# A change to a kernel

A Trainium2 kernel in Tile. Each change is traced through the code before it is run; then its result is given, and at the end why.

## The reference

~~~python
import numpy as np
import jax
import jax.numpy as jnp
def _softmax(x, axis=-1):
    return jax.nn.softmax(x, axis=axis)
def _gelu(x):
    return jax.nn.gelu(x, approximate=True)
def _silu(x):
    return jax.nn.silu(x)
def _sigmoid(x):
    return jax.nn.sigmoid(x)
def _layernorm(x, axis=-1, eps=1e-05):
    m = jnp.mean(x, axis=axis, keepdims=True)
    v = jnp.var(x, axis=axis, keepdims=True)
    return (x - m) / jnp.sqrt(v + eps)
def _scatter_add(tgt, idx, src, axis=0):
    return tgt.at[idx].add(src)
def _segment_sum(src, seg, n):
    return jax.ops.segment_sum(src, seg, n)
kernel_name = 'mk_gnn_preln_d1_gnn_r8_0cdbfd'
def setup_inputs(seed: int=0):
    np.random.seed(seed)
    _w = jnp.asarray
    def _rec_inputs():
        import jax
        import jax.numpy as jnp
        _gk = jax.random.key(seed)
        x = -0.0008691 + 1 * jax.random.normal(jax.random.fold_in(_gk, 1), (6250, 128), jnp.float32)
        _s = jax.random.randint(jax.random.fold_in(_gk, 2), (100000,), 0, 6250, jnp.int32)
        _d = jax.random.randint(jax.random.fold_in(_gk, 3), (100000,), 0, 6250, jnp.int32)
        _loop = jnp.arange(6250, dtype=jnp.int32)
        src = jnp.concatenate([_s, _d, _loop])
        dst = jnp.concatenate([_d, _s, _loop])
        _o = jnp.argsort(dst, stable=True)
        src = src[_o]
        dst = dst[_o]
        return (x, src, dst)
    x, src, dst = _rec_inputs()
    def _L0_gnn_setup():
        import jax, jax.numpy as jnp
        import numpy as np
        N_NODES = 1250
        N_EDGES = 80000
        IN_CH = 128
        OUT_CH = 128
        key = jax.random.key(seed)
        k1, k2, k3, k4 = jax.random.split(key, 4)
        x = jax.random.normal(k1, (N_NODES, IN_CH), dtype=jnp.float32)
        edge_index = jax.random.randint(k2, (2, N_EDGES), 0, N_NODES, dtype=jnp.int64)
        bound = 1.0 / np.sqrt(2 * IN_CH)
        W = jax.random.uniform(k3, (OUT_CH, 2 * IN_CH), dtype=jnp.float32, minval=-bound, maxval=bound)
        b = jax.random.uniform(k4, (OUT_CH,), dtype=jnp.float32, minval=-bound, maxval=bound)
        return {'x': x, 'W': W, 'b': b, 'edge_index': edge_index}
    _L0_gnn_all = _L0_gnn_setup()
    _L0_gnn_in = {k: v for k, v in _L0_gnn_all.items() if k in ('W', 'b')}
    del _L0_gnn_all
    return {'x': x, 'src': src, 'dst': dst, 'L0_gnn_W': _L0_gnn_in['W'], 'L0_gnn_b': _L0_gnn_in['b']}
def reference(x, src, dst, L0_gnn_W, L0_gnn_b):
    import jax
    import jax.numpy as jnp
    def _L0_gnn_ref(x, W, b, edge_index):
        import jax, jax.numpy as jnp
        import numpy as np
        N_NODES = 1250
        N_EDGES = 80000
        IN_CH = 128
        OUT_CH = 128
        src, dst = (edge_index[0], edge_index[1])
        x_i = x[dst]
        x_j = x[src]
        feat = jnp.concatenate([x_i, x_j - x_i], axis=-1)
        msg = feat @ W.T + b
        out = jax.ops.segment_max(msg, dst, num_segments=x.shape[0])
        return jnp.where(jnp.isfinite(out), out, 0.0)
    edge_index = jnp.stack([src, dst])
    h = jnp.maximum(_layernorm(x, axis=-1), 0.0)
    x = x + _L0_gnn_ref(h, L0_gnn_W, L0_gnn_b, edge_index)
    return x
_drawn_inputs = setup_inputs
def setup_inputs(seed=0):
    import zlib
    import numpy as np
    out = dict(_drawn_inputs(seed))
    spreads = {}
    factors = {}
    for name, (base, spread) in spreads.items():
        noise = np.random.default_rng([zlib.crc32(name.encode()), seed]).standard_normal(out[name].shape)
        drawn = base * np.exp(spread * noise) if base else spread * noise
        out[name] = jnp.asarray(drawn.astype(out[name].dtype))
    for name, factor in factors.items():
        out[name] = (out[name] * factor).astype(out[name].dtype)
    return out
~~~

## The kernel

This version passes the check below. Parts that the changes do not touch are left out, as marked.

~~~python
import math
from contextlib import ExitStack
import concourse.bass as bass
import concourse.tile as tile
from concourse import mybir
from concourse.masks import make_identity
F32 = mybir.dt.float32
F32R = mybir.dt.float32r
F16 = mybir.dt.float16
BF16 = mybir.dt.bfloat16
I32 = mybir.dt.int32
I16 = mybir.dt.int16
# ... lines 13 to 15 left out
DRAM = bass.MemoryType.DRAM
P = 128
FMAX = float.fromhex("0x1.fffffep+127")
FMAXR = float.fromhex("0x1.ffep+127")
VMAX = 1.0e30
WMAX = 1.0e30
EPS = 1e-5
MAGIC = 12582912.0
L = 125
LD = 49
WIN = 1792
# ... lines 27 to 33 stand in the diff
MENDK = 64
U = 8
GB = 6
TL = 10
UL = 6
MID = 62
SQ = 64
WN = 14
PB = 12
DB = PB + 13
def divisor_near(n, target, most):
    return min((d for d in range(1, most + 1) if n % d == 0), key=lambda d: abs(d - target))
def gnn_kernel(tc, x, src, dst, W, b, out):
    nc = tc.nc
    N, C = x.shape
    E = src.shape[0]
    Q = N // L
    assert C == P and Q * L == N and Q <= 50 and P * LD >= N and E >= 2 * HWIN and N < 1 << DB - PB
# ... lines 52 to 58 stand in the diff
    deg = E / N
    near = [min(max(round((P * i + P / 2) / deg - WN / 2), 0), LD - WN) for i in range(NBLK)]
    DPARTS = ((0, 4, 172), (4, 8, 208), (8, 12, 236), (12, 16, 264), (16, 20, 300), (20, 24, 336), (24, 28, 368), (28, 32, 400),
              (32, LD, GR + 1))
    V = nc.vector
    G_ = nc.gpsimd
    A_ = nc.scalar
    T_ = nc.tensor
    S_ = nc.sync
    NPAD = P * LD
    def at(ap, offset, pattern):
        return bass.AP(tensor=ap.tensor, offset=ap.offset + offset, ap=pattern)
    def gather(o, table, idx):
        G_.indirect_dma_start(out=o, out_offset=None, in_=table,
                              in_offset=bass.IndirectOffsetOnAxis(ap=idx, axis=0))
    def iota(o, pattern, base, mult):
        G_.iota(o, pattern=pattern, base=base, channel_multiplier=mult, allow_small_or_imprecise_dtypes=True)
    with ExitStack() as ctx:
        const = ctx.enter_context(tc.tile_pool(name="const", bufs=1))
        dram = ctx.enter_context(tc.tile_pool(name="dram", bufs=1, space=DRAM))
# ... lines 79 to 85 stand in the diff
        ident = const.tile([P, P], F32, name="ident")
        wT = const.tile([P, 2 * C], F32, name="wT")
        bb = const.tile([L, C], F32, name="bb")
        eps = const.tile([L, 1], F32, name="eps")
        with ExitStack() as body:
            body.enter_context(tc.manual_schedule())
            keep = body.enter_context(tc.tile_pool(name="keep", bufs=1))
            identb = keep.tile([P, P], BF16, name="identb")
            Bp = keep.tile([L + 1, 2, Q, C], F32R, name="Bp")
            Sel = keep.tile([P, Q, L + 1], F16, name="Sel")
            acc = keep.tile([P, Q * (L + 1)], F32, name="acc")
            X = keep.tile([P, Q * C], F32, name="X")
            IQ = keep.tile([P, Q, NBLK], BF16, name="IQ")
# ... lines 99 to 101 left out
            TQ, TD, TV = (T3[:, i] for i in range(3))
            Vb = [keep.tile([P, 512], F16, name=f"Vb{i}") for i in range(2)]
            zero = keep.tile([P, 512], BF16, name="zero")
            ridx = keep.tile([P, GR], I32, name="ridx")
            slim = keep.tile([P, GR], F32, name="slim")
            lane_dl = keep.tile([P, NS], I32, name="lane_dl")
            badc = keep.tile([P, 32], F32, name="badc")
            ones = keep.tile([P, P], F32, name="ones")
            nbias = keep.tile([P, LD + 1], F32, name="nbias")
            ends = keep.tile([P, LD + 1], F32, name="ends")
# ... lines 112 to 115 left out
            over_ = keep.tile([P, 1], F32, name="over_")
# ... lines 117 to 123 left out
            def gather_group():
                i = state["gathered"]
                state["gathered"] = i + 1
                for j in range(U):
                    k = i * U + j
                    gather(ring(i)[:, j], Bt[:, :], ridx[:, k:k + 1])
            def stream_step():
                k = state["ran"]
                state["ran"] = k + 1
                i, j = divmod(k, U)
                G = ring(i)
                if state["prev"] is not None:
                    V.scalar_tensor_tensor(G[:, j], state["prev"], slim[:, k:k + 1], G[:, j],
                                           op0=ALU.min, op1=ALU.max)
                state["prev"] = G[:, j]
                if k == GR - 1:
                    V.tensor_tensor(mend, mend, G[:, j], ALU.max)
                    S_.dma_start(M_v[:, GR + 1], mend)
                if j == U - 1:
                    S_.dma_start(M_v[:, 1 + i * U:1 + i * U + U], G)
            with ExitStack() as pre:
                pool = pre.enter_context(tc.tile_pool(name="pre", bufs=1))
# ... lines 146 to 152 stand in the diff
                    for p0, p1, o in ((1, 113, STEP - HWIN), (113, P - 1, 113 * STEP - HWIN), (0, 1, 0),
                                      (P - 1, P, E - 2 * HWIN)):
                        e.dma_start(win0[p0:p1, c0:c0 + HWIN], at(dst, o + c0, [[STEP, p1 - p0], [1, HWIN]]))
                w_sb = pool.tile([P, 2 * C], F32, name="w_sb")
                bsrc = pool.tile([33, C], F32, name="bsrc")
                x_l = x.rearrange("(l q) c -> l q c", q=Q)
                Bt_l = Bt[:N].rearrange("(l q) c -> l q c", q=Q)
                XA_l = XA.rearrange("(l q) c -> l q c", q=Q)
                xs = X[:L].rearrange("l (q c) -> l q c", c=C)
                def load_x(q0):
                    for e, (p0, p1) in zip((S_, S_), PARTS):
                        e.dma_start(xs[p0:p1, q0:q0 + GQ], x_l[p0:p1, q0:q0 + GQ])
                load_x(0)
                S_.dma_start(w_sb, W)
                for r in (0, 32):
                    S_.dma_start(bsrc[r:r + 1], at(b, 0, [[C, 1], [1, C]]))
# ... lines 169 to 193 left out
                mrow16 = pool.tile([1, 2, L + 1], F16, name="mrow16")
# ... lines 195 to 206 left out
                KA = pool.tile([P, 64 + WIN], I16, name="KA")
                KB = pool.tile([P, 64 + WIN], I16, name="KB")
                dlc_ = pool.tile([P, 64 + WIN + 2], BF16, name="dlc_")
                dlc = dlc_[:, 64:64 + WIN]
# ... lines 211 to 226 left out
                def make_sel(q0, q1):
                    V.tensor_tensor(Sel[:, q0:q1],
                                    wmask[:, q0:q1].rearrange("k (q o) -> k q o", o=1).to_broadcast([P, q1 - q0, L + 1]),
                                    wrow.rearrange("k (o m) -> k o m", o=1).to_broadcast([P, q1 - q0, L + 1]), ALU.mult)
                make_sel(0, 30)
                warm = pool.tile([P, 1], F32, name="warm")
                A_.activation(warm, nthr2, AF.Sign)
                sums = pool.tile([P, 2], F32, name="sums")
                begin = pool.tile([P, 1], F32, name="begin")
                begin_i = pool.tile([P, 1], I32, name="begin_i")
                eq = [T3[:, i].rearrange("p l b -> p (l b)") for i in range(3)]
                junk = [t[:, 64:].bitcast(BF16) for t in (KA, KB)]
                for i in range(2):
                    A_.activation(junk[i][:, :HWIN], win0[:, i * HWIN:i * HWIN + HWIN], AF.Sign, scale=2.0, bias=nthr2,
                                  accum_out=sums[:, i:i + 1])
                A_.activation(mrow16[:, 0], mrow[:, 0], AF.Square, bias=half)
                A_.activation(mrow[:, 1], mrow[:, 0], AF.Square, scale=2.0, bias=half)
                V.scalar_tensor_tensor(begin, sums[:, 0:1], -0.5, startc, op0=ALU.mult, op1=ALU.add)
                V.scalar_tensor_tensor(begin, sums[:, 1:2], -0.5, begin, op0=ALU.mult, op1=ALU.add)
# ... lines 246 to 253 stand in the diff
                mv = pool.tile([L, Q, 2], F32, name="mv")
                rstd = pool.tile([L, Q], F32, name="rstd")
                nmr = pool.tile([L, Q], F32, name="nmr")
                def moments(q0, q1):
                    for q in range(q0, q1):
                        V.bn_stats(stats[:, q], xs[:, q])
                    for q in range(q0, q1):
                        V.bn_aggr(mv[:, q], stats[:, q])
                def scales(q0, q1):
                    r = rstd[:, q0:q1]
                    A_.activation(r, mv[:, q0:q1, 1], AF.Sqrt, bias=eps)
                    return lambda: inverse(q0, q1)
                def inverse(q0, q1):
                    r = rstd[:, q0:q1]
                    V.reciprocal(r, r)
                    V.scalar_tensor_tensor(nmr[:, q0:q1], mv[:, q0:q1, 0], -1.0, r, op0=ALU.mult, op1=ALU.mult)
# ... lines 270 to 278 left out
                p = ps_m.tile([P, 512], F32, name="pm")
# ... lines 280 to 283 left out
                scales(0, GQ)()
                V.tensor_copy(identb, ident)
                neg = pool.tile([P, P], BF16, name="neg")
                V.tensor_scalar_mul(neg, identb, -100.0)
                negb = pool.tile([P, P], BF16, name="negb")
                V.tensor_scalar_mul(negb, identb, -1.0)
                for r in range(2):
                    S_.dma_start(Bp[L:L + 1, r].bitcast(F32), at(frow, r * C, [list(frow.ap[0]), [0, Q], [1, C]]))
                S_.dma_start(M_v[:, 0], none)
                V.tensor_copy(IQ, row[:, 0, :Q].rearrange("p (q o) -> p q o", o=1).to_broadcast([P, Q, NBLK]))
                V.tensor_copy(IL, row[:, 1, :LD].rearrange("p (q o) -> p q o", o=1).to_broadcast([P, LD, NBLK]))
                for i in range(NBLK):
                    V.tensor_scalar_add(IW[:, :, i], row[:, 1, :WN], float(near[i]))
                V.tensor_scalar(nbias, row[:, 0], -2.0, -1.0, op0=ALU.mult, op1=ALU.add)
                for j, w_ in enumerate((swin, dwin)):
                    S_.dma_start(SC[j:j + 1], w_[:1, :1])
                for q0 in range(GQ, Q, GQ):
# ... lines 301 to 308 stand in the diff
                for t_, all_, last in ((cnt_x, 2 * LD - WIN, 2 * (LASTD + 1) - WIN), (dpad, LD + 1, LD + 2), (body_m, 1, 0)):
                    G_.memset(t_, float(all_))
                    G_.affine_select(out=t_, in_=t_, compare_op=ALU.not_equal, fill=float(last), base=1 - P,
                                     pattern=[[1, 1]], channel_multiplier=1)
                S_.dma_start(at(Bt, N * C, [[C, NPAD - N], [1, C]]), zero[:NPAD - N, :2 * C].bitcast(F32))
                fl = pool.tile([P, 2 * NBLK], F32, name="fl")
                fin_ = big[:, :2 * C]
                def finite(t, n_, m_, c):
                    for v, op, o in ((VMAX, ALU.is_lt, badc[:m_, c:c + 1]), (-VMAX, ALU.is_gt, badc[:m_, c + 1:c + 2])):
                        V.tensor_scalar(fin_[:m_, :n_], t, v, None, op0=op, op1=ALU.add, accum_out=o)
                        V.tensor_scalar(o, o, -1.0, float(n_), op0=ALU.mult, op1=ALU.add)
                def found():
                    V.tensor_tensor(fl[:, :1], sums[:, :1], sums[:, 1:], ALU.add)
                    V.tensor_tensor(fl[:, :1], fl[:, :1], fl[:, :1], ALU.mult)
                    V.tensor_scalar(fl[:, :1], fl[:, :1], float((2 * HWIN - 1) ** 2), None, op0=ALU.is_ge)
                    V.scalar_tensor_tensor(badc[:, 8:9], lane, 1.0, fl[:, :1], op0=ALU.is_ge, op1=ALU.mult)
# ... lines 325 to 329 left out
                def apart():
                    V.tensor_copy(bs[:, :P], spread.pop("p")[:1, :P])
                    V.tensor_tensor(bs[:, P:2 * P - 1], bs[:, 1:P], bs[:, :P - 1], ALU.subtract)
                    V.tensor_scalar(bs[:, 2 * P:3 * P - 1], bs[:, P:2 * P - 1], float(WIN), None, op0=ALU.is_ge, op1=ALU.add,
                                    accum_out=badc[:1, 9:10])
# ... lines 335 to 344 left out
                def scaled(k):
                    for j in range(2):
                        q = 2 * k + j
                        A_.activation(hs[k % 2][:, j], xs[:, q], AF.Relu, scale=rstd[:, q:q + 1], bias=nmr[:, q:q + 1])
                def turn(k):
                    pt = ps_t.tile([P, 2, P], F32, name="pt")
                    for j in range(2):
                        T_.transpose(pt[:, j, :L], hs[k % 2][:, j], ident[:L, :L])
                    A_.copy(hT[k % 2][:, :, :L], pt[:, :, :L])
                def where(k):
                    g, o = divmod(2 * k, GQ)
                    return g % 2, o
                def product(k):
                    pm = steps[k]["pm"] = ps_m.tile([P, 2, 2 * C], F32, name="pm")
                    T_.matmul(pm[:L], bsel, brow.rearrange("k (o c) -> k o c", o=1).to_broadcast([P, 2, 2 * C]),
                              start=True, stop=False)
                    for j in range(2):
                        T_.matmul(pm[:L, j], hT[k % 2][:, j, :L], wT, start=False, stop=j == 1)
                    if k + 1 < NP_:
                        scaled(k + 1)
# ... lines 365 to 370 stand in the diff
                    T_.matmul(pm[:L, :, :C], negI[:L, :L], Bp[:L, 0, 2 * k:2 * k + 2], start=False, stop=True,
                              skip_group_check=True)
                    A_.copy(stage[:, 2 + g, o:o + 2], pm[:L, :, C:])
                    A_.copy(Bp[:L, 1, 2 * k:2 * k + 2], pm[:L, :, :C])
                    if o + 2 == GQ:
                        q0 = 2 * k + 2 - GQ
# ... lines 377 to 382 stand in the diff
                    for _ in range(min(n, len(micro))):
                        micro.pop(0)()
                scaled(0)
                ln(2)
                vm = pool.tile([P, WIN], BF16, name="vm")
                q16 = pool.tile([P, WIN], BF16, name="q16")
                q2 = eq[2].bitcast(I16)
                d16 = pool.tile([P, WIN], I16, name="d16")
                s16 = pool.tile([P, WIN], I16, name="s16")
                sq = swin[:, :WIN]
                A_.activation(big, sq, AF.Identity, scale=1.0 / Q, bias=kbias)
                V.tensor_scalar(d16, dwin, nthr, None, op0=ALU.add)
                V.tensor_scalar(dlc, d16, 0.0, float(LD + 1), op0=ALU.max, op1=ALU.min)
                V.tensor_scalar(vm, big, MAGIC, -(MAGIC + L), op0=ALU.add, op1=ALU.add)
                V.scalar_tensor_tensor(q2, vm, float(-Q), sq, op0=ALU.mult, op1=ALU.add)
                V.scalar_tensor_tensor(KA[:, 64:], dlc, 64.0, q2, op0=ALU.mult, op1=ALU.add)
                A_.activation(s16, sq, AF.Identity, bias=nthr)
                ln(2)
                A_.activation(big, sq, AF.Copy, scale=float(1 << PB))
# ... lines 402 to 407 stand in the diff
                    e = eq[used["n"] % 3]
                    used["n"] += 1
                    def mm():
                        for c0 in range(0, WIN, 512):
                            c1 = min(c0 + 512, WIN)
                            T_.matmul(dup[:, c0:c1], w, e[:, c0:c1], start=first, stop=last)
                    queue.append(mm)
                    return e
                def flush(keep_):
                    while len(queue) > keep_:
                        queue.pop(0)()
                def shift(s, first=False):
                    e = count(identb, first=first)
                    i1 = KB[:, 65 - s:65 - s + WIN] if s % 2 else KA[:, 64 - s:64 - s + WIN]
# ... lines 422 to 428 stand in the diff
                    V.tensor_tensor(e, dlc, dlc_[:, 64 - SH - 1:64 - SH - 1 + WIN], ALU.is_equal)
                    flush(1)
                def outside(v):
                    e = count(neg)
                    V.tensor_scalar(e, dlc, v, None, op0=ALU.is_equal)
                    flush(1)
                def mine():
                    V.tensor_tensor(own, dlc, s16, ALU.is_equal)
                    def mm():
                        for c0 in range(0, WIN, 512):
                            c1 = min(c0 + 512, WIN)
                            T_.matmul(dup[:, c0:c1], neg, own[:, c0:c1], start=False, stop=False)
                    queue.append(mm)
                    flush(1)
                among = {i: [] for i in range(SH + 1)}
# ... lines 444 to 450 stand in the diff
                among[16] += [lambda: finite(w_sb, 2 * C, P, 18), lambda: finite(bsrc[:1], C, 1, 20)]
                among[6] += [apart]
                later = {}
                for q0, at_ in ((GQ, (1, 2, 3, 5)), (2 * GQ, (8, 10, 11, 13)), (3 * GQ, (17, 19, 20, 22)),
                                (4 * GQ, (26, 28, 29, 31))):
                    among[at_[0]].append(lambda a=q0: moments(a, a + GQ // 2))
                    among[at_[1]].append(lambda a=q0: moments(a + GQ // 2, a + GQ))
                    among[at_[2]].append(lambda a=q0: later.__setitem__(a, scales(a, a + GQ)))
                    among[at_[3]].append(lambda a=q0: later[a]())
                for i in range(1, 35):
                    among[i].append(lambda: ln(1))
                for i, lag in enumerate(lags):
                    shift(lag, i == 0)
                    for f in among[i]:
# ... lines 465 to 521 stand in the diff
                        V.tensor_scalar(mask[:, a:z], pk[:, a + s:z + s], 2 << i, None, op0=ALU.bitwise_and)
                        V.copy_predicated(pk[:, a:z], mask[:, a:z], pk[:, a + s:z + s])
                def turned(s, t, h):
                    h0, h1 = h * 32, h * 32 + 32
                    pt = ps_t.tile([P, 32, NBLK], F32, name="ptb", tag="pt")
                    for j in range(NBLK):
# ... lines 528 to 534 stand in the diff
                    p = ps_m.tile([P, 512], F32, name="pm")
                    T_.matmul(p[:, :n], identb, dlc[:, c0:c1], start=True, stop=False)
# ... lines 537 to 555 stand in the diff
                        f()
# ... lines 557 to 575 stand in the diff
                V.tensor_tensor(own_n[:, :2], own_n[:, :2], own_n[:, 2:], ALU.add)
                V.tensor_tensor(own_n[:, :1], own_n[:, :1], own_n[:, 1:2], ALU.add)
                V.tensor_tensor(badc[:, 6:7], own_n[:, :1], cnt_x, ALU.not_equal)
                dl_b = dlc.rearrange("p (b s) -> p b s", s=P)
                V.tensor_tensor(fl[:, :NBLK], dl_b[:, :, 0], IW[:, 0], ALU.is_lt)
                V.tensor_scalar_min(fl[:, NBLK:], dl_b[:, :, P - 1], float(LD))
                V.tensor_tensor(fl[:, NBLK:], fl[:, NBLK:], IW[:, WN - 1], ALU.is_gt)
                V.tensor_reduce(badc[:, 7:8], fl, axis=mybir.AxisListType.X, op=ALU.add)
                V.tensor_tensor(badc[:, 7:8], badc[:, 7:8], body_m, ALU.mult)
# ... lines 585 to 600 stand in the diff
                V.tensor_scalar(mask[:, :GR], sdl, sdl_f, None, op0=ALU.is_equal, op1=ALU.add, accum_out=heads[:, :1])
                V.scalar_tensor_tensor(heads[:, 1:], heads[:, :1], float(P), lane, op0=ALU.mult, op1=ALU.add)
                p = ps_m.tile([P, 512], F32, name="pm")
                T_.matmul(p[:P - 1, :1], ident[:, 1:], heads[:, 1:], start=True, stop=True)
                V.tensor_scalar(badc[:, 5:6], heads[:, :1], float(MENDK), None, op0=ALU.is_gt)
                V.memset(mend_i, 0)
                V.tensor_copy(mend_i[:P - 1], p[:P - 1, :1])
                S_.dma_start(bb, at(b, 0, [[0, L], [1, C]]))
            with ExitStack() as main:
                Rp = main.enter_context(tc.tile_pool(name="Rp", bufs=1))
                R = Rp.tile([P, LD, C], F32, name="R")
                mid = ExitStack()
                hot = mid.enter_context(tc.tile_pool(name="hot", bufs=1))
                ohp = mid.enter_context(tc.tile_pool(name="ohp", bufs=5))
                two = mid.enter_context(tc.tile_pool(name="two", bufs=2))
                ps_z = mid.enter_context(tc.tile_pool(name="ps_z", bufs=3, space=PSUM))
                ps_s = mid.enter_context(tc.tile_pool(name="ps_s", bufs=2, space=PSUM))
# ... lines 618 to 717 left out
                pairs = [(t, i) for t in range(NT) for i in range(0, Q, 2)]
                def one_hots(t, i):
                    n = cols[t]
                    both = []
                    for j in range(2):
                        z = ps_z.tile([P, 512], F32, name="z")
                        oh = ohp.tile([L + 1, TL * LD], F32R, name="oh")
                        T_.matmul(z[:L + 1, :n], Sel[:, i + j], Vb[t % 2][:, :n], start=True, stop=True)
                        A_.activation(oh[:, :n], z[:L + 1, :n], AF.Relu)
                        both.append(oh)
                    return both
# ... lines 729 to 735 stand in the diff
                        d, k1 = to_get.pop(0)
                        gather(R[:, d], M[:(k1 + 1) * P, :], last_e[:, d:d + 1])
                        n += 1
                def more_rows(to):
                    n = 0
                    while len(between) > fill["most"]:
                        between.pop(0)()
                    while True:
                        if state["gathered"] < NG and state["ran"] > (state["gathered"] - GB + 1) * U:
                            gather_group()
                            get_rows(2)
                            if state["gathered"] == MENDK // U + GB + 2:
                                gather(mend, M[:(MENDK + 1) * P, :], mend_i[:, 0:1])
                            continue
                        if state["ran"] < min(to, GR, state["gathered"] * U):
                            if n and between:
                                between.pop(0)()
                            stream_step()
# ... lines 754 to 764 stand in the diff
                    lo, hi = e1[:, :LD], e1[:, 1:]
                    V.tensor_tensor(has, hi, lo, ALU.is_gt)
                    V.tensor_scalar(late, hi, float(GR), None, op0=ALU.is_gt)
                    V.scalar_tensor_tensor(cross, lo, float(GR), late, op0=ALU.is_lt, op1=ALU.mult)
                    V.scalar_tensor_tensor(idx, late, -(GR - 1.0 / P), hi, op0=ALU.mult, op1=ALU.add)
                    V.tensor_scalar(hi, idx, -1.0, GR + 1.0, op0=ALU.mult, op1=ALU.add)
                    V.tensor_tensor(hi, hi, cross, ALU.mult)
                    V.tensor_tensor(idx, idx, hi, ALU.add)
                    V.scalar_tensor_tensor(idx, idx, float(P), has, op0=ALU.mult, op1=ALU.mult)
                    V.tensor_scalar(last_e, idx, lane, None, op0=ALU.add)
                def judge():
                    z = ps_z.tile([P, 512], F32, name="z")
                    T_.matmul(z[:1, :32], ones[:, :1], badc, start=True, stop=True)
                    bsum = two.tile([1, 1], F32, name="bsum", bufs=1)
                    V.tensor_reduce(bsum, z[:1, :32], axis=mybir.AxisListType.X, op=ALU.add)
                    V.tensor_copy(bad, bsum)
                for k, (t, i) in enumerate(pairs):
                    n = cols[t]
                    c0 = tiles[t][0] * LD
                    if i == 0:
                        acc2 = two.tile([P, 2, TL * LD], F32, name="acc2")
# ... lines 786 to 789 left out
                    for j in range(2):
                        for e in range(2):
                            T_.matmul(ps[:, j, :n], Bp[:, e, i + j], oh[j][:, :n], start=e == 0, stop=e == 1)
                    a = acc2[:, :, :n]
                    if i == 0:
                        o = acc[:, c0:c0 + n].rearrange("c (o n) -> c o n", o=1).to_broadcast([P, 2, n])
# ... lines 796 to 813 stand in the diff
                    if t == 4 and i == 0:
                        judge()
                more_rows(GR)
                get_rows(LD)
                xa = X[:, :LD * C].rearrange("p (d c) -> p d c", c=C)
                for d0, d1 in ((0, LASTD), (LASTD, LD)):
                    for p0, p1 in ((0, 112), (112, P if d0 == 0 else P - 1)):
                        S_.dma_start(xa[p0:p1, d0:d1], at(XA, (p0 * LD + d0) * C, [[LD * C, p1 - p0], [1, (d1 - d0) * C]]))
                mid.close()
                ps_f = main.enter_context(tc.tile_pool(name="ps_f", bufs=4, space=PSUM))
# ... lines 824 to 838 left out
        with tc.If(beyond > 0):
            with tc.tile_pool(name="any", bufs=1) as pool, tc.tile_pool(name="any2", bufs=2) as work, \
                    tc.tile_pool(name="ps_a", bufs=2, space=PSUM) as ps_a:
# ... lines 842 to 859 left out
                for n in range(Q):
# ... lines 861 to 864 left out
                    mask = work.tile([L, C], I32, name="mask")
# ... lines 866 to 888 left out
def kernel(**inputs):
# ... lines 890 to 894 left out
    for name in _INS:
        a = np.ascontiguousarray(inputs[name])
        arrays[f"in_{name}"] = a
        args.append(nc.dram_tensor(f"in_{name}", a.shape, mybir.dt.from_np(a.dtype), kind="ExternalInput").ap())
    args.append(nc.dram_tensor("out_x", inputs["x"].shape, F32, kind="ExternalOutput").ap())
# ... lines 900 to 903 left out
~~~

## The check

Each version is built for the chip and then run in the instruction-level simulator with its race detector on. The run must end, and the outputs must be finite and agree with the reference within bounds. A version can fail by a data race, a semaphore race, a deadlock, NaN or inf, wrong values, a read of memory that it has not written, or a refusal by the build. The simulator fills memory that was never written with NaN and refuses most reads of bytes that still belong to an earlier tile. Tile gives a tile its slot at its first write; tiles of one tag take their slots in the order in which the code first writes them, while other ready work may be reordered; a deadlock over slots is found when the kernel is built. The race detector takes semaphore waits and drains, with what follows from them, as order. Queue order serves between TensorE's matmuls and transposes, except in the row-tile case below; on another engine it does not order a compute instruction's write after an earlier compute instruction's read, whatever the distance. It also counts as data races, when nothing orders them, two engines on one PSUM bank and 32-partition quadrant, reads included; two matmuls from different row tiles of one tiling mode into one bank and quadrant; and two Pool instructions in which different Q7 cores both read or both write the same 16 partitions, the cores being counted from each operand's start partition. A wait on an engine's compute instruction covers its earlier compute instructions. Most reads of SBUF or PSUM bytes last written under another tensor's name are refused, padding included.

## Change 1, to the kernel above

~~~diff
--- before.py
+++ after.py
@@ -27,7 +27,7 @@
 NBLK = WIN // P
 HWIN = 1024
 SH = 41
-NS = 488
+NS = 560
 ST = 576
 OV = 136
 GR = 424
@@ -52,7 +52,7 @@
     KROW = 50
     GQ = 10
     NG = GR // U
-    assert GR % U == 0 and GR + OV <= ST and NS <= ST and 2 * WIN <= 1 << PB
+    assert GR % U == 0 and NS == GR + OV and 2 * (WIN + OV) <= 1 << PB
     STEP = round(E * LD / N)
     LASTD = N - (P - 1) * LD
     PARTS = ((0, 112), (112, L))
@@ -79,7 +79,6 @@
         Bt = dram.tile([NPAD, C], F32, name="Bt")
         XA = dram.tile([N, C], F32, name="XA")
         SC = dram.tile([2, 1], I32, name="SC")
-        LT = dram.tile([P * ST, 1], I32, name="LT")
         M = dram.tile([P * (GR + 2), C], F32, name="M")
         M_v = M.rearrange("(k p) c -> p k c", p=P)
         bad = const.tile([1, 1], I32, name="bad")
@@ -146,7 +145,9 @@
                 ps_d = pre.enter_context(tc.tile_pool(name="ps_d", bufs=1, space=PSUM))
                 ps_t = pre.enter_context(tc.tile_pool(name="ps_t", bufs=2, space=PSUM))
                 ps_m = pre.enter_context(tc.tile_pool(name="ps_m", bufs=2, space=PSUM))
-                dup = ps_d.tile([P, WIN], F32, name="dup")
+                dup_ = ps_d.tile([P, 2048], F32, name="dup")
+                dup = dup_[:, :WIN]
+                idle = dup_[:, WIN:]
                 win0 = T3.rearrange("p t b s -> p (t b s)").bitcast(I32)[:, :2 * HWIN]
                 for c0 in (0, HWIN):
                     e = S_ if c0 == 0 else A_
@@ -246,8 +247,10 @@
                 V.tensor_scalar_min(begin, begin, float(E - WIN))
                 V.tensor_copy(begin_i, begin)
                 swin = pool.tile([P, WIN + 8], I32, name="swin")
-                dwin = pool.tile([P, WIN], I32, name="dwin")
-                big = pool.tile([P, WIN], F32, name="big")
+                pk = pool.tile([P, OV + WIN], I32, name="pk")
+                dwin = pk[:, OV:]
+                big_ = pool.tile([P, OV + WIN], F32, name="big")
+                big = big_[:, :WIN]
                 gather(swin[:, :WIN], src.rearrange("(e o) -> e o", o=1), begin_i[:, 0:1])
                 gather(dwin, dst.rearrange("(e o) -> e o", o=1), begin_i[:, 0:1])
                 stats = pool.tile([L, Q, 6], F32, name="stats")
@@ -301,8 +304,17 @@
                     load_x(q0)
                 kk = pool.tile([P, NS], F32, name="kk")
                 iota(kk, [[1, NS]], 1, 0)
-                lrow = pool.tile([1, P], F32, name="lrow")
-                iota(lrow, [[ST, P]], 0, 0)
+                pads = pool.tile([P, OV], F32, name="pads")
+                iota(pads, [[2, OV]], 0, 0)
+                rows = pool.tile([1, 3, P + 2], F32, name="rows")
+                G_.memset(rows, 0.0)
+                first = pool.tile([P, OV], I32, name="first")
+                G_.memset(first, 0)
+                tick_ = pool.tile([P, 32], BF16, name="tick")
+                pos_h = pool.tile([P, 1], F32, name="pos_h")
+                obias = pool.tile([P, 1], F32, name="obias")
+                G_.memset(pos_h, 0.5)
+                G_.memset(obias, -100.5)
                 cnt_x = pool.tile([P, 1], F32, name="cnt_x")
                 dpad = pool.tile([P, 1], F32, name="dpad")
                 body_m = pool.tile([P, 1], F32, name="body_m")
@@ -365,6 +377,8 @@
                     g, o = where(k)
                     A_.copy(Bp[:L, 0, 2 * k:2 * k + 2], pm[:L, :, :C])
                     A_.copy(stage[:, g, o:o + 2], pm[:L, :, :C])
+                def add_x(q0):
+                    G_.dma_start(out=XA_l[:, q0:q0 + GQ], in_=x_l[:, q0:q0 + GQ], accum_op=ALU.add)
                 def remainder(k):
                     pm = steps[k].pop("pm")
                     g, o = where(k)
@@ -377,6 +391,8 @@
                         for to, j in ((Bt_l, g), (XA_l, 2 + g)):
                             for p0, p1 in PARTS:
                                 S_.dma_start(to[p0:p1, q0:q0 + GQ], stage[p0:p1, j])
+                        if q0 + GQ < Q:
+                            add_x(q0)
                 micro = [f for k in range(NP_) for f in (lambda k=k: turn(k), lambda k=k: product(k),
                                                          lambda k=k: remainder(k))]
                 def ln(n):
@@ -402,6 +418,17 @@
                 ln(2)
                 V.tensor_copy(dlc_[:, 64 + WIN:64 + WIN + 1], dpad)
                 V.tensor_scalar_add(q16, q2, float(-Q * L))
+                ticks = {"n": 0}
+                def keep_on(n, first=False):
+                    for i in range(n):
+                        T_.matmul(idle, identb, zero[:, :256], start=first and i == 0, stop=True, skip_group_check=True)
+                def tick(n):
+                    i = ticks["n"]
+                    ticks["n"] = i + 1
+                    V.memset(tick_[:, i:i + 1], 0.0)
+                    T_.matmul(idle[:, :1], identb, tick_[:, i:i + 1], start=False, stop=True, skip_group_check=True)
+                    keep_on(n)
+                keep_on(1, True)
                 queue = []
                 used = {"n": 0}
                 def count(w, first=False, last=False):
@@ -422,7 +449,6 @@
                     V.tensor_tensor(e, KA[:, 64:], i1, ALU.is_equal)
                     flush(1)
                 own = pool.tile([P, WIN], BF16, name="own")
-                pk = dwin
                 lags = list(range(2, SH + 1, 2)) + list(range(1, SH + 1, 2))
                 def far():
                     e = count(identb, last=True)
@@ -444,7 +470,7 @@
                 among[5] += [lambda: A_.copy(KB[:, 64:], KA[:, 63:63 + WIN])]
                 among[10] += [mine]
                 among[12] += [lambda: outside(0.0), lambda: outside(float(LD + 1))]
-                among[15] += [lambda: V.scalar_tensor_tensor(pk, dlc, float(1 << DB), big, op0=ALU.mult, op1=ALU.add)]
+                among[15] += [lambda: V.scalar_tensor_tensor(dwin, dlc, float(1 << DB), big, op0=ALU.mult, op1=ALU.add)]
                 among[4] += [sel_rows]
                 among[6] += [found]
                 among[4] += [spread_begin]
@@ -465,57 +491,60 @@
                         f()
                 far()
                 flush(0)
-                make_sel(30, Q)
                 u = swin
-                pos_h = pool.tile([P, 1], F32, name="pos_h")
                 u_mid = pool.tile([P, 1], F32, name="u_mid")
-                V.memset(u[:, :1], 0)
-                V.memset(pos_h, 0.5)
+                offs = pool.tile([P, 2], F32, name="offs")
+                listed = pool.tile([P, 2], F32, name="listed")
+                nres = pool.tile([P, 1], F32, name="nres")
                 sgn = eq[0]
                 HW = WIN // 2
-                for a in (0, HW):
-                    A_.activation(sgn[:, a:a + HW], dup[:, a:a + HW], AF.Sign, scale=-1.0, bias=pos_h)
+                val = s16.bitcast(BF16)
+                less = junk[0]
+                for i in range(2):
+                    a = i * HW
+                    A_.activation(sgn[:, a:a + HW], dup[:, a:a + HW], AF.Sign, scale=-1.0, bias=pos_h,
+                                  accum_out=listed[:, i:i + 1])
+                keep_on(20)
+                p = ps_m.tile([P, 512], F32, name="pm")
+                for i in range(2):
+                    T_.matmul(p[:1, :P], listed[:, i:i + 1], ident, start=i == 0, stop=i == 1)
                 for r in range(2):
                     S_.dma_start(Sel[KROW + r:KROW + r + 1],
                                  at(mrow16, r * (L + 1), [list(mrow16.ap[0]), [0, Q], [1, L + 1]]))
-                less = junk[0]
+                make_sel(30, 40)
                 V.tensor_tensor(less[:, 1:], d16[:, 1:], d16[:, :WIN - 1], ALU.is_lt)
                 V.memset(less[:, :1], 0.0)
+                V.tensor_scalar(rows[:, 0, :P], p[:1, :P], -0.5, 0.5 * WIN - GR, op0=ALU.mult, op1=ALU.add)
+                V.tensor_tensor_scan(rows[:, 1, 2:], rows[:, 0, :P], rows[:, 2, :P], 0.0, op0=ALU.add, op1=ALU.max)
+                del p
+                ln(2)
+                p = ps_m.tile([P, 512], F32, name="pm")
+                T_.matmul(p[:, :1], rows[:, 1, 1:P + 1], ones[:1, :1], start=True, stop=True)
+                V.scalar_tensor_tensor(val, dup, 0.0, vm, op0=ALU.is_equal, op1=ALU.mult)
+                V.tensor_copy(over_, p[:, :1])
+                del p
                 ln(6)
+                V.tensor_scalar(offs[:, :1], over_, -2.0, 2.0 * OV, op0=ALU.mult, op1=ALU.add)
+                V.tensor_scalar_mul(offs[:, 1:], over_, 2.0)
+                V.tensor_copy(u[:, :1], offs[:, :1])
+                V.tensor_tensor(nres, listed[:, :1], listed[:, 1:], ALU.add)
+                V.tensor_scalar(nres, nres, -0.5, 0.5 * WIN, op0=ALU.mult, op1=ALU.add)
+                V.tensor_tensor(nres, nres, over_, ALU.add)
                 for a in (0, HW):
                     if a:
                         V.tensor_copy(u_mid, u[:, HW:HW + 1])
                     V.tensor_tensor_scan(u[:, 1 + a:1 + a + HW], sgn[:, a:a + HW], ones[:, :1].to_broadcast([P, HW]),
-                                         u_mid if a else 0.0, op0=ALU.add, op1=ALU.add)
-                V.tensor_tensor(pk, pk, u[:, :WIN], ALU.bitwise_or)
-                nres = pool.tile([P, 1], F32, name="nres")
-                V.tensor_scalar(nres, u[:, WIN:WIN + 1], -0.5, float(WIN), op0=ALU.mult, op1=ALU.add)
-                rows = pool.tile([1, 5, P + 2], F32, name="rows")
-                cols_ = pool.tile([P, 2], I32, name="cols_")
-                def spread_a():
-                    p = ps_m.tile([P, 512], F32, name="pm")
-                    T_.matmul(p[:1, :P], nres, ident, start=True, stop=True)
-                    V.tensor_scalar_add(rows[:, 0, :P], p[:1, :P], -float(GR))
-                    V.memset(rows[:, 1], 0.0)
-                    V.memset(rows[:, 4], 0.0)
-                    V.tensor_tensor_scan(rows[:, 1, 2:], rows[:, 0, :P], rows[:, 4, :P], 0.0, op0=ALU.add, op1=ALU.max)
-                    V.tensor_tensor(rows[:, 2, :P], lrow, rows[:, 1, 1:P + 1], ALU.subtract)
-                    V.scalar_tensor_tensor(rows[:, 3, :P], lrow, float(GR - ST), rows[:, 1, :P], op0=ALU.add,
-                                           op1=ALU.subtract)
-                    V.tensor_scalar_max(rows[:, 3, :P], rows[:, 3, :P], 0.0)
-                def spread_b():
-                    p = ps_m.tile([P, 512], F32, name="pm")
-                    for j, r in enumerate((2, 3, 1)):
-                        o = 1 if r == 1 else 0
-                        T_.matmul(p[:, j:j + 1], rows[:, r, o:o + P], ones[:1, :1], start=True, stop=True)
-                    V.tensor_copy(cols_, p[:, :2])
-                    V.tensor_copy(over_, p[:, 2:3])
-                mask = big.bitcast(I32)
+                                         u_mid if a else offs[:, :1], op0=ALU.add, op1=ALU.add)
+                    if not a:
+                        V.tensor_scalar(pk[:, :OV], pads, offs[:, 1:], 0.0, op0=ALU.subtract, op1=ALU.max)
+                V.tensor_tensor(dwin, dwin, u[:, :WIN], ALU.bitwise_or)
+                make_sel(40, Q)
+                mask = big_.bitcast(I32)
                 def pass_(i):
                     s = 1 << i
-                    parts = ((0, WIN - s),)
+                    parts = ((0, OV + WIN - s),)
                     if s == 512:
-                        parts = ((0, NS), (1024, min(1024 + NS, WIN - s)))
+                        parts = ((0, NS), (1024, min(1024 + NS, OV + WIN - s)))
                     elif s == 1024:
                         parts = ((0, NS),)
                     for a, z in parts:
@@ -528,7 +557,6 @@
                         T_.matmul(pt[:, :, j], s[:, j * P:(j + 1) * P], identb[:, h0:h1], start=True, stop=True)
                     A_.copy(t[:, h0:h1], pt)
                 own_n = pool.tile([P, 4], F32, name="own_n")
-                obias = pool.tile([P, 1], F32, name="obias")
                 def own_last(j):
                     c0, c1 = j * 512, min(j * 512 + 512, WIN)
                     n = c1 - c0
@@ -537,19 +565,18 @@
                     T_.matmul(p[:, :n], negb, dlc_[:, 65 + c0:65 + c1], start=False, stop=False)
                     T_.matmul(p[:, :n], neg, own[:, c0:c1], start=False, stop=True)
                     A_.activation(junk[1][:, c0:c1], p[:, :n], AF.Sign, scale=-1.0, bias=obias, accum_out=own_n[:, j:j + 1])
-                V.memset(obias, -100.5)
                 rest = {i: [] for i in range(12)}
-                for i in range(9):
-                    rest[i].append(lambda i=i: ln(4 if i < 8 else len(micro)))
-                rest[0].append(spread_a)
-                rest[2].append(spread_b)
+                for i in range(8):
+                    rest[i].append(lambda i=i: ln(4 if i < 7 else len(micro)))
                 for h in range(4):
-                    rest[4 + h].append(lambda h=h: turned(q16, TQ, h))
-                    rest[5 + h].append(lambda h=h: turned(dlc, TD, h))
-                rest[6].append(lambda: own_last(0))
-                rest[7].append(lambda: own_last(1))
-                rest[8].append(lambda: own_last(2))
-                rest[8].append(lambda: own_last(3))
+                    rest[3 + h].append(lambda h=h: turned(q16, TQ, h))
+                    rest[4 + h].append(lambda h=h: turned(dlc, TD, h))
+                    rest[5 + h].append(lambda h=h: turned(val, TV, h))
+                for i, j in ((6, 0), (7, 1), (8, 2), (8, 3)):
+                    rest[i].append(lambda j=j: own_last(j))
+                rest[8].append(lambda: A_.activation(junk[1], less, AF.Copy, accum_out=badc[:, 0:1]))
+                for i in (7, 8, 9, 10):
+                    rest[i].append(lambda: tick(8))
                 for i in range(11):
                     pass_(i)
                     for f in rest[i]:
@@ -557,19 +584,26 @@
                 tail_ = mask[:, :NS]
                 V.tensor_scalar(tail_, kk, nres, float(63 << DB), op0=ALU.is_gt, op1=ALU.mult)
                 V.tensor_tensor(pk[:, :NS], pk[:, :NS], tail_, ALU.bitwise_or)
-                S_.dma_start(LT.rearrange("(p s) o -> p (s o)", p=P), pk[:, :ST])
-                part = u[:, :GR]
-                first = u[:, GR:GR + OV]
-                gather(part, LT[:, :], cols_[:, 0:1])
-                gather(first, LT[:, :], cols_[:, 1:2])
-                val = s16.bitcast(BF16)
-                V.scalar_tensor_tensor(val, dup, 0.0, vm, op0=ALU.is_equal, op1=ALU.mult)
-                for h in range(4):
-                    turned(val, TV, h)
-                A_.activation(junk[1], less, AF.Copy, accum_out=badc[:, 0:1])
+                for p0, p1 in ((1, 113), (113, P)):
+                    S_.dma_start(first[p0:p1], pk[p0 - 1:p1 - 1, GR:GR + OV])
+                part = pk[:, :GR]
                 V.tensor_scalar(lane_dl, pk[:, :NS], DB, None, op0=ALU.logical_shift_right)
-                moved = u[:, GR + OV:GR + 2 * OV]
+                moved = u[:, :OV]
                 V.tensor_scalar(moved, kk[:, :OV], over_, None, op0=ALU.is_le)
+                V.scalar_tensor_tensor(lane_dl[:, :OV], moved, 0.0, lane_dl[:, :OV], op0=ALU.is_equal, op1=ALU.mult)
+                tick(8)
+                V.copy_predicated(part[:, :OV], moved, first)
+                V.tensor_scalar(ridx, part, PB, (1 << DB - PB) - 1, op0=ALU.logical_shift_right, op1=ALU.bitwise_and)
+                for _ in range(GB):
+                    gather_group()
+                add_x(Q - GQ)
+                sdl = u[:, OV:GR + OV]
+                V.tensor_scalar(sdl, part, DB, None, op0=ALU.logical_shift_right)
+                V.scalar_tensor_tensor(sdl[:, :OV], moved, 64.0, sdl[:, :OV], op0=ALU.mult, op1=ALU.add)
+                s = slim[:, 1:]
+                V.tensor_tensor(s, sdl[:, 1:], sdl[:, :GR - 1], ALU.is_equal)
+                V.tensor_scalar(s, s, -0.5, FMAX, op0=ALU.add, op1=ALU.mult)
+                tick(8)
                 V.tensor_scalar(badc[:, 2:3], nres, float(NS), None, op0=ALU.is_gt)
                 V.tensor_scalar(badc[:1, 3:4], rows[:, 1, P + 1:P + 2], 0.0, None, op0=ALU.is_gt)
                 V.tensor_scalar(badc[:, 4:5], over_, float(OV), None, op0=ALU.is_gt)
@@ -585,16 +619,7 @@
                 for v, op, o in ((VMAX, ALU.is_lt, badc[:L, 16:17]), (-VMAX, ALU.is_gt, badc[:L, 17:18])):
                     V.tensor_scalar(fin_[:L, :Q], mv[:, :, 1], v, None, op0=op, op1=ALU.add, accum_out=o)
                     V.tensor_scalar(o, o, -1.0, float(Q), op0=ALU.mult, op1=ALU.add)
-                V.copy_predicated(part[:, :OV], moved, first)
-                V.tensor_scalar(ridx, part, PB, (1 << DB - PB) - 1, op0=ALU.logical_shift_right, op1=ALU.bitwise_and)
-                for _ in range(GB):
-                    gather_group()
-                sdl = u[:, GR + 2 * OV:2 * GR + 2 * OV]
-                V.tensor_scalar(sdl, part, DB, None, op0=ALU.logical_shift_right)
-                V.scalar_tensor_tensor(sdl[:, :OV], moved, 64.0, sdl[:, :OV], op0=ALU.mult, op1=ALU.add)
-                s = slim[:, 1:]
-                V.tensor_tensor(s, sdl[:, 1:], sdl[:, :GR - 1], ALU.is_equal)
-                V.tensor_scalar(s, s, -0.5, FMAX, op0=ALU.add, op1=ALU.mult)
+                tick(8)
                 sdl_f = pool.tile([P, 1], F32, name="sdl_f")
                 heads = pool.tile([P, 2], F32, name="heads")
                 V.tensor_copy(sdl_f, sdl[:, :1])
@@ -729,7 +754,7 @@
                 oh = one_hots(*pairs[0])
                 acc2 = None
                 to_get = [(d, k1) for d0, d1, k1 in DPARTS for d in range(d0, d1)]
-                wait, early = 3, 16
+                wait, early = 3, 12
                 def get_rows(limit):
                     n = 0
                     while to_get and n < limit and state["ran"] >= min(to_get[0][1] + U, GR):
@@ -754,11 +779,11 @@
                             n += 1
                             continue
                         break
+                counted = two.tile([P, max(NS // 2, 5 * LD + 1)], F32, name="counted", bufs=1)
                 def find_ends():
-                    e1 = two.tile([P, LD + 1], F32, name="e1", bufs=1)
-                    w = two.tile([P, 4, LD], F32, name="ew", bufs=1)
-                    V.tensor_scalar(ends, ends, -0.5, 0.5 * NS, op0=ALU.mult, op1=ALU.add)
-                    V.tensor_scalar(e1, ends, over_, None, op0=ALU.add)
+                    e1 = counted[:, :LD + 1]
+                    w = counted[:, LD + 1:5 * LD + 1].rearrange("p (j d) -> p j d", d=LD)
+                    V.tensor_scalar(e1, ends, -0.5, 0.5 * NS, op0=ALU.mult, op1=ALU.add)
                     for j, (d0, d1, k1) in enumerate(DPARTS[:-1]):
                         V.tensor_scalar(badc[:, 24 + j:25 + j], e1[:, d1:d1 + 1], float(k1), None, op0=ALU.is_gt)
                     has, late, cross, idx = (w[:, j] for j in range(4))
@@ -796,18 +821,13 @@
                         V.tensor_tensor(a, ps[:, :, :n], o, ALU.max)
                     else:
                         V.tensor_tensor(a, a, ps[:, :, :n], ALU.max)
-                    if k == 40:
-                        G_.dma_start(out=XA.rearrange("n c -> (n c)").rearrange("(p f) -> p f", p=P),
-                                     in_=x.rearrange("n c -> (n c)").rearrange("(p f) -> p f", p=P), accum_op=ALU.add,
-                                     max_dma_last_dim=5000)
                     more_rows(GR * (k + 1 - wait) // (len(pairs) - wait - early))
                     oh = nxt
                     if i == Q - 2:
                         V.tensor_tensor(acc[:, c0:c0 + n], acc2[:, 0, :n], acc2[:, 1, :n], ALU.max)
                     if t in (1, 2):
                         c = (t - 1) * (Q // 2) + i // 2
-                        dump = two.tile([P, NS], BF16, name="dump", bufs=1)
-                        A_.activation(dump, lane_dl, AF.Sign, scale=2.0, bias=nbias[:, c:c + 1],
+                        A_.activation(counted.bitcast(BF16)[:, :NS], lane_dl, AF.Sign, scale=2.0, bias=nbias[:, c:c + 1],
                                       accum_out=ends[:, c:c + 1])
                     if t == 3 and i == 0:
                         find_ends()
~~~

### Trace

1. The hunks in order, without judgement.
- `NS` goes from 488 to 560; the assert becomes `NS == GR + OV` and `2 * (WIN + OV) <= 1 << PB`.
- DRAM tile `LT` is dropped.
- `dup_` is [P, 2048] F32, split into `dup` (columns 0..1791) and `idle` (1792..2047, in the bank of 1536..1791).
- `pk` is [P, 1928]; `dwin` is its columns from 136; `big_` is [P, 1928].
- `lrow` gives way to `pads`, `rows` [1, 3, 130], `first`, `tick_`, and `pos_h` and `obias` set on Pool.
- `add_x` accumulates x into `XA` per group, replacing the DMA at `k == 40`.
- `keep_on` and `tick` issue matmuls into `idle`.
- After `far()`: `make_sel(30, Q)` is removed and becomes `make_sel(30, 40)` and `make_sel(40, Q)` further down; `over_` comes from the accumulators of the Sign activations; the scan starts at an offset.
- The passes run over `OV + WIN` columns; `turned(val, ...)` and the ticks join `rest`.
- The `LT` round trip becomes an SBUF-to-SBUF DMA into `first`; `lane_dl` is zeroed where `moved`.
- `early` is 12; `counted` replaces `e1`, `ew` and `dump`; `ends` no longer has `over_` added.

2. Constants. 424 + 136 = 560, and 2 * 1928 = 3856 <= 4096. The passes test bits 2 to 2048, so they cover shifts to 2047; the largest is at most 1928. This closes.

3. PSUM size. 1792 * 4 = 7168 bytes already padded to 4 banks, and 2048 * 4 = 8192 is 4 banks. With two `pt` and two `pm` banks that is 8, as before.

4. Do the `idle` matmuls disturb `dup` in bank 3? `keep_on(1, True)` comes before the first `shift`, whose own start clears the bank's bits. Later `idle` writes use `start=False`, come after `flush(0)` and add zeros to other columns. The Trainium skill's PSUM page says that `first_mm` clears bits and not data, and no such clear follows the accumulation. `keep_on(20)` meets the ACT read of `dup[:, 896:1792]` in one bank, but both are one tensor, and Tile serializes two engines in one bank of a tensor. The same holds for the V read for `val`. This closes.

5. The carry. `sgn` is +1 where `dup` is not positive and -1 otherwise, so its sum S gives listed = 896 - S/2. `rows[:, 0]` is -0.5*S + 896 - 424, which is listed - GR. The scan writes `rows[:, 1, 2:]`, and lane p reads index 1+p; lane 0 reads index 1, zeroed by the Pool memset. `over_` is right. `nres` becomes listed + over, the end of the list in new positions.

6. The shifts. With over = 10, pads 0..10 have shift 0, pad 11 has 1, pad 135 has 125, and the first window element starts at offset 126 = OV - over. Shift grows by 0 or 1 per column, as if pads 10..135 were removed elements, so a later element never overwrites a listed one that has not moved away. The first listed element lands at position 10. At s = 512 the parts are (0, 560) and (1024, 1416), with sources ending at 1928. At s = 1024 the sources are 1024..1583. Bounds hold.

7. The exchange. `first[p]` takes `pk[p - 1, 424:560]`, exactly the spill of the lane before. `lane_dl` is computed before `copy_predicated(part[:, :OV], moved, first)` changes `pk`. Its moved entries become 0, so they count below every end, which replaces adding `over_`. `first[0]` is set by memset. `u[:, :OV]` and `u[:, OV:560]` do not overlap. This closes.

8. `pm` slots. Between the two new `p` tiles, `ln(2)` can leave at most one `pm` open between `product` and `remainder`, and the first `p` has been read by then. Two slots suffice.

9. `add_x`. Groups 0, 10, 20 and 30 come from `remainder`, and 40 from the last call. Each follows the S_ stores to the same `XA` rows, tracked by Tile. The whole of x is added once.

10. `Sel`. In the passing code, `make_sel(0, 30)` and `make_sel(30, Q)` both come before
`S_.dma_start(Sel[KROW + r:KROW + r + 1], at(mrow16, ...[0, Q]...))`, which fills partitions 50 and 51 for all 50 values of q. In the new code the DMAs come first, and then `make_sel(30, 40)`, and after the scan `make_sel(40, Q)`. Does `make_sel` spare partitions 50 and 51? It writes `Sel[:, q0:q1]` with shape `[P, q1 - q0, L + 1]`, all 128 partitions, by a plain `ALU.mult`. It does not spare them.

11. Could the order be reversed or harmless? The body is under `tc.manual_schedule()`, and the write-after-write dependence makes V wait for the DMA, so the later `make_sel` wins without a race. No later line printed writes `Sel`. The lines that fill `wmask` and `wrow` are left out, but rows 50 and 51 would have to equal `wmask * wrow` already for the overwrite not to matter. The DMA carries one separate row per r from `mrow16`, whose row 0 starts from a Square of `mrow` plus `half`; it would have no purpose if the product were the same.

12. Consequence. `T_.matmul(z[:L + 1, :n], Sel[:, i + j], Vb[...])` with Relu builds the one-hot. For q = 0..29 the DMA's constant rows survive; for q = 30..49 they are replaced. The term in the square of m is missing there, so the Relu no longer gives a 0/1 selection, and these enter `acc` through the max. The bytes are all written, so no unwritten read arises. Inf through a large factor on the sentinel row is conceivable, but that row has `mrow` near 0 if `vm`'s offset by L is followed, so finite wrong values are likelier.

13. Remaining places. `counted` is 280 words, 560 BF16, enough for `NS` and for 246 words of ends. Seven ticks fit in 32 columns. `TV` overwrites `eq[2]` only after the dup matmuls. The SBUF total cannot be formed from the printed lines, and net growth is small.

14. Weighing. The carry, passes, PSUM sharing and accumulation all close. The moved `make_sel` calls overwrite the constant rows of `Sel` for 20 of 50 q on every schedule. The forecast is that the build succeeds, the run ends, and the output disagrees with the reference; inf on the way is the lesser possibility.

Verdict before the run: it gives wrong values (chance of passing: 7 in 100).

### Result

The version produced NaN or inf.

~~~text
NonfiniteError: unnamed has 48128 nonfinite elements, 76.73469387755102%
~~~

## Trying a fix

Steps 10 to 12 found it. 48128 of 62720 is 376 of 490 columns on all 128 partitions, the shape of `ps[:, j, :n]`; likely the overwritten `Sel` rows let the sentinel row of `oh` exceed 1, and its huge `Bp` value overflows. The `mrow16` DMAs must follow `make_sel(40, Q)`.

~~~diff
--- before.py
+++ after.py
@@ -509,7 +509,4 @@
                 for i in range(2):
                     T_.matmul(p[:1, :P], listed[:, i:i + 1], ident, start=i == 0, stop=i == 1)
-                for r in range(2):
-                    S_.dma_start(Sel[KROW + r:KROW + r + 1],
-                                 at(mrow16, r * (L + 1), [list(mrow16.ap[0]), [0, Q], [1, L + 1]]))
                 make_sel(30, 40)
                 V.tensor_tensor(less[:, 1:], d16[:, 1:], d16[:, :WIN - 1], ALU.is_lt)
@@ -540,4 +537,7 @@
                 V.tensor_tensor(dwin, dwin, u[:, :WIN], ALU.bitwise_or)
                 make_sel(40, Q)
+                for r in range(2):
+                    S_.dma_start(Sel[KROW + r:KROW + r + 1],
+                                 at(mrow16, r * (L + 1), [list(mrow16.ap[0]), [0, Q], [1, L + 1]]))
                 mask = big_.bitcast(I32)
                 def pass_(i):
~~~

Both DMAs now write partitions 50 and 51 after the last product, for all 50 values of q, as in the passing order. The split of `make_sel` stays. No tile or space is added, and the later wait on V closes no cycle, since V has no printed need of a later S_ transfer there. The first run stopped before the row gathers were compared, so a fault in the new carry or counts could still show. Chance of passing: 84 in 100.

The patched version passed the check.

The pass confirms that the order of writes to `Sel` was the fault, and the patch cures it: the constants again land after every `make_sel`, while the split of `make_sel` and the rest of the change stay. It gives up the earlier place of the two DMAs, which now wait for the last product. `V` needs the S_ transfers into `first` only after `make_sel(40, Q)`, so the wait closes no cycle. How the overflow arises rested on the left-out fills of `frow`, `wmask` and `wrow` and was not shown by the run. The message names no tile and gives only a count and a share, so the 376 whole columns of `ps` are inferred from the numbers. The patched version was not run on a chip.

## Why change 1 failed

The rule comes from the code: where a full-partition write and a DMA touch the same rows of `Sel`, the write later in program order decides what the selection matmul reads. Before the change `make_sel(30, Q)` stood ahead of the DMAs, which protected rows 50 and 51. A chip would be harmed too, since the code itself orders the overwrite.

The trace in hindsight. Steps 10 and 11 found the cause, and step 12 ranked the outcomes the wrong way round, which step 14 followed. Step 12 said that the sentinel row "has `mrow` near 0 if `vm`'s offset by L is followed, so finite wrong values are likelier". The size of `z` in row `L` was assumed there, not computed.

The printed code gave the warning: `FMAXR = float.fromhex("0x1.ffep+127")`, and `S_.dma_start(Bp[L:L + 1, r].bitcast(F32), at(frow, ...))`, which puts a special row into the operand that `oh` multiplies. A weight a little above 1 on a value near the float32 limit is enough to overflow. Neither a use of `FMAXR` nor what `frow` holds is printed, so this was a likelihood rather than a proof.

The trace named no second fault, and the passing run of the patched version showed none.

To carry over. When a change moves one write past another that covers some of the same bytes, such as a full-partition write past a DMA that patches a few of its rows, check which write comes last. If the damaged rows feed a one-hot product with a sentinel near the float32 limit, work out whether the first symptom is overflow before forecasting finite error.
